# A change to a kernel

A Trainium2 kernel in raw Bass. Each change is traced through the code before it is run; then its result is given, and at the end why.

## The inputs

From the reference program:

~~~python
kernel_name = 'mk_prb_d1_jaxref_r8_70d9e1'
~~~

The reference program's inputs, by name, type and shape:

~~~text
L0_attn_hidden_states: float32 [1, 2048, 256]
L0_attn_Wq: float32 [256, 256]
L0_attn_bq: float32 [256]
L0_attn_Wk: float32 [256, 256]
L0_attn_bk: float32 [256]
L0_attn_Wv: float32 [256, 256]
L0_attn_bv: float32 [256]
L0_attn_Wo: float32 [256, 256]
L0_attn_bo: float32 [256]
L0_ffn_router_w: float32 [8, 256]
L0_ffn_gate_w: float32 [8, 176, 256]
L0_ffn_up_w: float32 [8, 176, 256]
L0_ffn_down_w: float32 [8, 256, 176]
~~~

## The kernel

This version passes the check below. Parts that the changes do not touch are left out, as marked.

~~~python
from contextlib import ExitStack
import concourse.bass as bass
from concourse import mybir
ALU = mybir.AluOpType
ACT = mybir.ActivationFunctionType
AX = mybir.AxisListType
F32 = mybir.dt.float32
BF16 = mybir.dt.bfloat16
F16 = mybir.dt.float16
I32 = mybir.dt.int32
U32 = mybir.dt.uint32
P = 128
S, HID, HEADS = 2048, 256, 16
DH = HID // HEADS
NT = S // P
HC = HID // P
START = -(-S // 10)
RECENT = S // 4
NK = START + RECENT
E, I = 8, 176
IH = I // 2
EPS = 1e-5
SCALE = DH ** -0.5
NSLOT = NT + E - 1
QB = 512
NQB = S // QB
CHUNKS = [(0, P, 0), (P, START - P, 1)] + [
    (START + P * j, P, (S - RECENT) // P + j) for j in range(RECENT // P)]
NCH = len(CHUNKS)
KR = 6 * DH
KM = KR + 2
UNITS = NCH * NQB
RING = 3
VW = 32
CW = 32
LOADS = 6 * 16
ORDER = ("MSMSSSMP" + "MSMSSSMP" + "SMMSSP" + "SMSMSSSMP" + "MSMSSSMP" + "SMMSSSP")
assert (ORDER.count("S"), ORDER.count("M"), ORDER.count("P")) == (UNITS, NT, NCH)
ROUNDS = (HEADS - 4) // RING
XR = 4
EARLY_MAX = 6 * 512
EARLY_TILES = [(0, t) for t in range(NT)] + [(1, t) for t in range(NT // 2)]
TURN_AT = 19
EARLY_AT = {7 + n: (None, n) for n in range(7)}
EARLY_AT.update({14 + n: (7 + 2 * n, 8 + 2 * n) for n in range(7)})
EARLY_AT.update({21: (None, 21), NSLOT: (22, None), NSLOT + 1: (23, None)})
assert sorted(n for pair in EARLY_AT.values() for n in pair if n is not None) == list(range(len(EARLY_TILES)))
C_ID, C_TRI, C_ONE, C_CNT = 0, P, 2 * P, 3 * P
C_REV = C_CNT + NT
C_SLOT = C_REV + E
C_END = C_SLOT + NSLOT
def layer(nc, x_d, wqk_d, wv_d, wo_d, bqk_d, bvo_d, rt_d, gu_d, dn_d, tab_d, const_d,
          q_dram, k_dram, o_dram, sum_dram, recip_dram, sorted_dram, y_dram, out_d):
    with ExitStack() as ctx:
        def sb(name, shape, dt=F32):
            return ctx.enter_context(nc.sbuf_tensor(name, shape, dt))
        def sem(name):
            return ctx.enter_context(nc.semaphore(name))
        x_sb = sb("x_sb", [P, NT, HID])
        xn = sb("xn", [P, NT, HID])
# ... lines 61 to 63 left out
        tab = sb("tab", [P, 2, S])
        wqk = sb("wqk", [P, 4, HC * HID])
        wv = sb("wv", [P, HC * HID])
        wo = sb("wo", [P, HC * HID])
        rt = sb("rt", [P, HC * VW])
        bqk = sb("bqk", [P, 2 * HC])
        bvo = sb("bvo", [P, 2 * HID])
        const = sb("const", [P, C_END])
# ... lines 72 to 80 left out
        v_all = sb("v_all", [P, HEADS * NCH * VW])
# ... lines 82 to 91 left out
        rstd = sb("rstd", [P, NT])
        shift = sb("shift", [P, NT])
# ... lines 94 to 135 left out
        prob = [probs[:, 0, :], dn[:, 0:S], probs[:, 1, :], probs[:, 2, :],
                wqk[:].rearrange("p w n -> p (w n)"), gu[:, 0:S]]
        ps = ctx.enter_context(nc.psum_tensor("ps", [P, 8 * 512], F32))
        def bank(n):
            return ps[:, 512 * n:512 * n + 512]
        turned_neg = ps[0:2 * NT, 2048 - P // 2:2048].bitcast(BF16)
        turn_bank = 4 + (TURN_AT + 1) % 2
        early_turned_neg = ps[0:2 * NT, 512 * turn_bank + 512 - P // 2:512 * turn_bank + 512].bitcast(BF16)
        slot_sums = bank(1)[:, 2 * NT * E:2 * NT * E + NSLOT]
        ident, tri, ones = (const[:, c:c + P] for c in (C_ID, C_TRI, C_ONE))
        x_in = [sem(f"x_in{g}") for g in range(4)]
        x_first = sem("x_first")
        const_in, wqk_in, tab_in = sem("const_in"), sem("wqk_in"), sem("tab_in")
        wv_in, rt_in, gate_up_in, down_in, wo_in = (
            sem(n) for n in ("wv_in", "rt_in", "gate_up_in", "down_in", "wo_in"))
        dve_step = sem("dve_step")
        var_ready, std_ready, xn_ready = sem("var_ready"), sem("std_ready"), sem("xn_ready")
        scale_ready, xn_on_act = sem("scale_ready"), sem("xn_on_act")
        last_xnT_ready = sem("last_xnT_ready")
        xT_in_psum, xnT_ready = sem("xT_in_psum"), sem("xnT_ready")
        logits_ready, logits_read = sem("logits_ready"), sem("logits_read")
        logits_T_ready, logits_T_copied = sem("logits_T_ready"), sem("logits_T_copied")
# ... lines 158 to 166 left out
        ones_ready, id16_ready, iota_ready = sem("ones_ready"), sem("id16_ready"), sem("iota_ready")
# ... lines 168 to 191 left out
        PROJ = [(0, 0, START, 0), (0, S - RECENT, RECENT, START)] + [
            (1, QB * b, QB, QB * b) for b in range(NQB)]
        NPROJ = len(PROJ)
        LAST = NPROJ - 1
        def proj_bank(u, odd):
            at, n = 512 * (5 + 2 * odd if u == 0 else 6 + odd), PROJ[u][2]
            return ps[:, at:at + n]
        V_ORDER = (0, 1, 4, 5, 2, 3)
        def v_bank(c):
            at = 512 * (4, 4, 5, 5, 3, 3)[c] + HID * (c % 2)
            return ps[0:CHUNKS[c][1], at:at + HID]
        def rot_of(u, first):
            return rot[u % 4][:, first:4:2, 0:PROJ[u][2]]
        block = ctx.enter_context(nc.Block())
        @block.sync
        def _(sp):
            xv = x_d.rearrange("(t p) d -> p t d", p=P)
            sp.dma_start(x_sb[:, 0:2, :], xv[:, 0:2, :]).then_inc(x_first, 16)
            for g in range(4):
                t0 = 4 * g if g else 2
                sp.dma_start(x_sb[:, t0:4 * g + 4, :], xv[:, t0:4 * g + 4, :]).then_inc(x_in[g], 16)
                if g == 1:
                    sp.dma_start(const[:], const_d).then_inc(const_in, 16)
                    sp.dma_start(rt[:], rt_d).then_inc(rt_in, 16)
            sp.dma_start(wqk[:, 0:2, :].rearrange("p w n -> p (w n)"), wqk_d).then_inc(wqk_in, 16)
            sp.dma_start(bqk[:], bqk_d).then_inc(wqk_in, 16)
            sp.dma_start(wv[:], wv_d).then_inc(wv_in, 16)
            sp.dma_start(bvo[:], bvo_d.broadcast_to([P, 2 * HID])).then_inc(wv_in, 16)
            sp.dma_start(tab[:].rearrange("p a n -> p (a n)"), tab_d).then_inc(tab_in, 16)
            def store_part(u, part):
                is_q, t0, n, c0 = PROJ[u]
                sp.wait_ge((hi_ready, mid_ready, lo_ready)[part], u + 1)
                dst = (q_dram if is_q else k_dram)[part, :, c0:c0 + n].rearrange("(p two) n -> p two n", two=2)
                sp.dma_start(dst, parts[:, u % 2, part, :, 0:n]).then_inc(parts_stored[u % 2], 16)
            nv = xn_dram.rearrange("(t p) d -> p t d", p=P)
            for g in range(4):
                sp.wait_ge(xn_ready, g + 1)
                if g < 3:
                    sp.wait_ge(xn_on_act, g + 1)
                sp.dma_start(nv[:, 4 * g:4 * g + 4, :], xn[:, 4 * g:4 * g + 4, :]).then_inc(xn_stored, 16)
            sp.dma_start(gu[:], gu_d).then_inc(gate_up_in, 16)
            store_part(0, 0)
            sp.dma_start(dn[0:80, :], dn_d[0:80, :]).then_inc(down_in, 16)
            sp.dma_start(dn[80:IH, :], dn_d[80:IH, :]).then_inc(down_in, 16)
            sp.wait_ge(xs_in[1], 16)
            sp.dma_start(wo[:], wo_d).then_inc(wo_in, 16)
            def load_q(h, slot, part, c0=0, c1=S, done=qk_loaded):
                row, times = ((0, 3), (3, 2), (5, 1))[part]
                sp.dma_start(q_op[slot][DH * row:DH * (row + times), c0:c1],
                             q_dram[part:part + 1, bass.ds(h * DH, DH), c0:c1].rearrange("a d n -> d a n"
                                                                                     ).broadcast_to([DH, times, c1 - c0])
                             ).then_inc(done, 16)
            def load_k(h, slot, part):
                row, parts_of = ((0, 3), (3, 2), (5, 1))[part]
                sp.dma_start(k_op[slot][DH * row:DH * (row + parts_of), :],
                             k_dram[0:parts_of, bass.ds(h * DH, DH), :].rearrange("c d n -> d c n")
                             ).then_inc(qk_loaded, 16)
            def load_head(h, slot):
                for part in range(3):
                    load_q(h, slot, part)
                    load_k(h, slot, part)
            def store_ys(t):
                sp.wait_ge(ys_ready, t + 1)
                sp.dma_start(y_dram[t * P:t * P + P, :], ys[t % XR][:]).then_inc(ys_stored[t % XR], 16)
            def load_q_block(b, done):
                for part in range(3):
                    load_q(0, 0, part, QB * b, QB * b + QB, done)
            for u, part in ((0, 1), (0, 2), (1, 0), (1, 1), (1, 2)):
                store_part(u, part)
            STORE_AT = {2: ((2, 0),), 3: ((2, 1), (2, 2)), 5: ((3, 0),), 6: ((3, 1), (3, 2)), 7: ((4, 0),),
# ... lines 262 to 286 left out
            def load_neg(h, slot):
                sp.wait_ge(neg_copied, h + 1)
                sp.dma_start(q_op[slot][KR:KM, :].rearrange("s (t p) -> s t p", p=P),
                             neg_row[:, slot, :]).then_inc(neg_loaded, 16)
            def store_o(h, slot):
                sp.wait_ge(o_copied, h + 1)
                sp.dma_start(sum_dram[bass.ds(h, 1), :].rearrange("a (b n) -> (a b) n", b=NQB),
                             o_st[slot][DH:P:VW, :]).then_inc(sum_stored, 16)
                for b in range(NQB):
                    sp.dma_start(o_dram[bass.ds(h * DH, DH), QB * b:QB * b + QB],
                                 o_st[slot][VW * b:VW * b + DH, :]).then_inc(o_stored, 16)
                sp.wait_ge(sum_stored, (h + 1) * 16)
                sp.dma_start(sum_c[:, slot, :], sum_dram[bass.ds(h, 1), :].rearrange("a (p f) -> (a p) f", p=P)
                             ).then_inc(sum_in, 16)
            def store_recip(h, slot):
                sp.wait_ge(recip_done, h + 1)
                sp.dma_start(recip_dram[bass.ds(h, 1), :].rearrange("a (p f) -> (a p) f", p=P),
                             recip_c[:, slot, :]).then_inc(recip_stored, 16)
            def head_step(h, k, first=False, load=True, turn=True):
                if load:
                    if not first:
                        sp.wait_ge(scored, h * UNITS)
                    load_head(h + 2, (k + 2) % RING)
                if not first:
                    store_o(h - 1, (k - 1) % RING)
                if turn:
                    load_neg(h + 1, (k + 1) % RING)
                if not first:
                    store_recip(h - 1, (k - 1) % RING)
            def load_attn(h0, h1, done):
                m, p0, p1 = h0 * DH // P, h0 * DH % P, (h1 - 1) * DH % P + DH
                sp.wait_ge(o_stored, 16 * NQB * h1)
                sp.dma_start(attnT[p0:p1, m, :], o_dram[h0 * DH:h1 * DH, :]).then_inc(done, 16)
                sp.wait_ge(recip_stored, 16 * h1)
                for h in range(h0, h1):
                    sp.dma_start(recips[h * DH % P:h * DH % P + DH, m, :],
                                 recip_dram[h:h + 1, :].broadcast_to([DH, S])).then_inc(done, 16)
            load_neg(0, 0)
            for t in range(NSLOT - 2, NSLOT):
# ... lines 326 to 344 left out
            ov = out_d.rearrange("(t p) d -> p t d", p=P)
            for pair in range(NT // 2):
                sp.wait_ge(out_ready, pair + 1)
                sp.dma_start(ov[:, 2 * pair:2 * pair + 2, :], x_sb[:, 2 * pair:2 * pair + 2, :]
                             ).then_inc(out_stored, 16)
            sp.wait_ge(out_stored, 16 * (NT // 2))
        @block.gpsimd
        def _(pool):
            for n in range(RING):
                pool.memset(k_op[n][KR:KM, :], 1.0).then_inc(ones_ready, 1)
                pool.wait_ge(ones_ready, n + 1)
            pool.iota(lane, [[1, P]], base=0, channel_multiplier=0).then_inc(iota_ready, 1)
            pool.wait_ge(iota_ready, 1)
            pool.iota(token_id[:], [[P, NT]], base=0, channel_multiplier=1).then_inc(iota_ready, 1)
            pool.wait_ge(iota_ready, 2)
            pool.tensor_copy(lane16, lane).then_inc(iota_ready, 1)
            pool.wait_ge(iota_ready, 3)
            pool.memset(v_all[:], 1.0).then_inc(ones_ready, 1)
            pool.wait_ge(ones_ready, RING + 1)
            def gather(t):
                if t >= XR:
                    pool.wait_ge(xs_turned, t - XR + 1)
                pool.indirect_dma_start(
                    out=xs[t % XR], out_offset=None, in_=xn_dram,
                    in_offset=bass.IndirectOffsetOnAxis(ap=token_of[:, t:t + 1], axis=0)
                ).then_inc(xs_in[t % XR], 16)
            def copy_v(h, slot):
                pool.tensor_copy(v_op[slot][:], v_all[:, bass.ds(h * (NCH * VW), NCH * VW)]
                                 ).then_inc(v_loaded, 1)
            pool.wait_ge(xn_stored, 16 * 4)
            pool.wait_ge(token_ready, 1)
            for t in range(NSLOT):
                gather(t)
                if t == 6:
                    pool.wait_ge(v_read, NCH)
                    for h in range(RING):
                        copy_v(h, h)
            pool.wait_ge(route_ready, 1)
            pool.wait_ge(lo_ready, NPROJ)
            for n in range(XR):
                pool.wait_ge(ys_stored[n], 16 * len(range(n, NSLOT, XR)))
            pool.wait_ge(wv_in, 32)
            def gather_result(t):
                pool.indirect_dma_start(
                    out=y_tok[:, t, :], out_offset=None, in_=y_dram,
                    in_offset=bass.IndirectOffsetOnAxis(ap=row_of[:, t:t + 1], axis=0)
                ).then_inc(gathered, 16)
                pool.tensor_tensor(x_sb[:, t, :], x_sb[:, t, :], bvo[:, HID:2 * HID], ALU.add
                                   ).then_inc(residual_ready, 1)
            for h in range(RING, HEADS):
                pool.wait_ge(pv_done, (h - 2) * NCH)
                copy_v(h, h % RING)
                for t in range(2 * (h - RING), min(2 * (h - RING) + 2, NT)):
                    gather_result(t)
        @block.tensor
        def _(pe):
            def turn_pair(pair):
                b = pair % 4
                if pair >= 4:
                    pe.wait_ge(xnT_ready, pair - 3)
                if pair % 2 == 0 or pair == NT // 2 - 1:
                    pe.wait_ge(xn_ready, pair // 2 + 1)
                else:
                    pe.wait_ge(xn_on_act, pair // 2 + 1)
                for m in range(HC):
                    for j in range(2):
                        ins = pe.transpose(bank(b)[:, 256 * m + P * j:256 * m + P * j + P],
                                           xn[:, 2 * pair + j, P * m:P * m + P], ident)
                ins.then_inc(xT_in_psum, 1)
            def logits_part(b, m):
                return pe.matmul(bank(6)[VW * b:VW * b + VW, :], rt[:, VW * m:VW * m + VW],
                                 xnT[:, m, QB * b:QB * b + QB], start=m == 0, stop=m == HC - 1)
            def project_v(c):
                rows, tile = CHUNKS[c][1:]
                for m in range(HC):
                    ins = pe.matmul(v_bank(c), xnT[:, m, P * tile:P * tile + rows],
                                    wv[:, HID * m:HID * m + HID], start=m == 0, stop=m == HC - 1)
                ins.then_inc(v_in_psum, 1)
            def project(u, odds=(0, 1)):
                is_q, t0, n, _ = PROJ[u]
                for odd in odds:
                    if u >= 2:
                        pe.wait_ge(proj_read, 2 * (u - 1) + odd + 1)
                    for m in range(HC):
                        ins = pe.matmul(proj_bank(u, odd),
                                        wqk[:, is_q, HID * m + P * odd:HID * m + P * odd + P],
                                        xnT[:, m, t0:t0 + n], start=m == 0, stop=m == HC - 1)
                    ins.then_inc(proj_ready, 1)
            pe.wait_ge(const_in, 16)
            for pair in range(NT // 2):
                turn_pair(pair)
                if pair == 1:
                    pe.wait_ge(wqk_in, 32)
                    pe.wait_ge(xnT_ready, 1)
                    project(0)
                if pair == 3:
                    pe.wait_ge(rt_in, 16)
                    pe.wait_ge(xnT_ready, 2)
                    for m in range(HC):
                        logits_part(0, m)
            pe.wait_ge(wv_in, 32)
            project_v(V_ORDER[0])
            for b in range(1, NQB):
                pe.wait_ge(xnT_ready, min(2 * b + 2, NT // 2 - 1))
            pe.wait_ge(last_xnT_ready, 1)
            for m in range(HC):
                for b in range(1, NQB):
                    ins = logits_part(b, m)
            ins.then_inc(logits_T_ready, 1)
            project_v(V_ORDER[1])
            pe.wait_ge(logits_T_copied, 1)
            pe.wait_ge(proj_read, 2)
            for j in range(QB // P):
                ins = pe.transpose(bank(7)[:, P * j:P * j + P], logits_T[:, P * j:P * j + P], ident)
            ins.then_inc(logits_ready, 1)
            for c in V_ORDER[2:4]:
                project_v(c)
            pe.wait_ge(hot_ready, 1)
            pe.matmul(bank(1)[:, 0:NT * E], before_me, hot[:], start=True, stop=False)
# ... lines 464 to 467 left out
            pe.wait_ge(logits_read, 1)
            project(1)
            for c in V_ORDER[4:]:
                project_v(c)
            pe.wait_ge(slot_ready, 1)
            for t in range(NT):
                pe.wait_ge(lane_ready, t + 1)
                ins = pe.matmul(slot_sums, at_lane[:, t, :], token_in_slot[:, t, :],
                                start=t == 0, stop=t == NT - 1)
            ins.then_inc(slots_summed, 1)
            for u in (2, 3):
                project(u)
            def turn_rows(t):
                slot = t % XR
                pe.wait_ge(xs_in[slot], (t // XR + 1) * 16)
                if t > 0:
                    pe.wait_ge(xsT_ready, t)
                for m in range(HC):
                    ins = pe.transpose(bank(2)[:, P * m:P * m + P], xs[slot][:, P * m:P * m + P], ident)
                ins.then_inc(xs_turned, 1)
            expert_of = {}
            def load_expert(t):
                expert_of[t] = pe.value_load(expert[0:1, bass.ds(t, 1)], min_val=0, max_val=E - 1)
            def gate_up(t, b, free=True):
                e = expert_of[t]
                pe.wait_ge(xsT_ready, t + 1)
                if free:
                    pe.wait_ge(hid_done, t - 1)
                for m in range(HC):
                    ins = pe.matmul(bank(b)[:, 0:2 * I], xsT[b][:, P * m:P * m + P],
                                    gu[:, bass.ds(e * (HC * 2 * I) + 2 * I * m, 2 * I)],
                                    start=m == 0, stop=m == HC - 1)
                ins.then_inc(gu_done, 1)
            def down(t, b, free=True):
                e = expert_of.pop(t)
                pe.wait_ge(hidT_ready, t + 1)
                if free:
                    pe.wait_ge(ys_ready, t - 1)
                else:
                    pe.wait_ge(v_read, (2, 6)[t])
                for m in range(2):
                    ins = pe.matmul(bank(4 + b)[:, 0:HID], hidT[b][:, P * m:P * m + P],
                                    dn[:, bass.ds(e * (2 * HID) + HID * m, HID)],
                                    start=m == 0, stop=m == 1)
                ins.then_inc(down_done, 1)
            def turn_hidden(t, b):
                pe.wait_ge(hid_done, t + 1)
                if t > 0:
                    pe.wait_ge(hidT_ready, t)
                else:
                    pe.wait_ge(v_read, 4)
                for m in range(2):
                    ins = pe.transpose(bank(3)[0:IH, P * m:P * m + P], hid[b][:, IH * m:IH * m + IH], ident)
                ins.then_inc(hid_turned, 1)
            def early_max_tile(n):
                h, t = EARLY_TILES[n]
                if n:
                    pe.wait_ge(max_reduced, n)
                if n == NT:
                    pe.wait_ge(qk_loaded, 2 * LOADS)
                if h == 0 and t in (4, 8, 12):
                    pe.wait_ge(q_late[t // 4 - 1], 3 * 16)
                for c0, w in ((0, 512), (512, NK - 512)):
                    ins = pe.matmul(ps[:, EARLY_MAX + c0:EARLY_MAX + c0 + w], q_op[h][0:KR, P * t:P * t + P],
                                    k_op[h][0:KR, c0:c0 + w], start=True, stop=True)
                ins.then_inc(max_scored, 1)
# ... lines 534 to 546 left out
            def turn_neg(h, slot, into=turned_neg):
                pe.wait_ge(neg_ready, h + 1)
                pe.transpose(into, neg[:, slot, :], id16[:]).then_inc(neg_turned, 1)
# ... lines 550 to 578 left out
            PROJECT_IN = {0: (4, 1), 1: (LAST, 0), 2: (LAST, 1)}
# ... lines 580 to 588 left out
            def pv(h, c, slot, head0=False):
                rows = CHUNKS[c][1]
                pe.wait_ge(exp_done, h * UNITS + NQB * (c + 1))
                if c == 0:
                    pe.wait_ge(v_loaded, h + 1)
                    if not head0:
                        pe.wait_ge(o_copied, h)
                for b in range(NQB):
                    ins = pe.matmul(bank(7)[VW * b:VW * b + VW, :], v_op[slot][0:rows, VW * c:VW * c + VW],
                                    prob[c][0:rows, QB * b:QB * b + QB],
                                    start=c == 0, stop=c == NCH - 1)
                ins.then_inc(pv_done, 1)
            def head_step(h, k, first=False, rest_of_next=True, start_after=True):
                u = j = p = 0
                for what in ORDER:
# ... lines 604 to 631 left out
                    else:
# ... lines 633 to 636 left out
                        p += 1
            pe.wait_ge(ones_ready, RING + 1)
            pe.wait_ge(hidT_ready, NSLOT)
            head_step(0, 0, first=True)
# ... lines 641 to 646 left out
            def out_tile(t, m):
                pe.wait_ge(attn_ready, NQB * m + t // 4 + 1)
                ins = pe.matmul(ps[:, HID * t:HID * t + HID], attnT[:, m, P * t:P * t + P],
                                wo[:, HID * m:HID * m + HID], start=m == 0 and t % 2 == 0,
                                stop=m == HC - 1, skip_group_check=True)
                if m == HC - 1 and t % 2 == 1:
                    ins.then_inc(out_proj, 1)
# ... lines 654 to 662 left out
        def _(dve):
            steps = [0]
            def step(ins):
                steps[0] += 1
                ins.then_inc(dve_step, 1)
            def settle():
                dve.wait_ge(dve_step, steps[0])
            def moments(g):
                for t in range(4 * g, 4 * g + 4):
                    if t == 0:
                        dve.wait_ge(x_first, 16)
                    elif t == 2 or t % 4 == 0:
                        dve.wait_ge(x_in[g], 16)
                    step(dve.bn_stats(stats[:, t, :], x_sb[:, t, :]))
                settle()
                for t in range(4 * g, 4 * g + 4):
                    step(dve.bn_aggr(mv[:, t, :], stats[:, t, :]))
                settle()
                dve.tensor_scalar(var[:, 4 * g:4 * g + 4], mv[:, 4 * g:4 * g + 4, 1], EPS, None,
                                  ALU.add).then_inc(var_ready, 1)
            def normalize(g):
                dve.wait_ge(std_ready, g + 1)
                step(dve.reciprocal(rstd[:, 4 * g:4 * g + 4], std[:, 4 * g:4 * g + 4]))
                settle()
                dve.scalar_tensor_tensor(shift[:, 4 * g:4 * g + 4], mv[:, 4 * g:4 * g + 4, 0], -1.0,
                                         rstd[:, 4 * g:4 * g + 4], ALU.mult, ALU.mult).then_inc(scale_ready, 1)
                for t in range(4 * g, 4 * g + (2 if g < 3 else 4)):
                    ins = dve.tensor_scalar(xn[:, t, :], x_sb[:, t, :], mv[:, t, 0:1], rstd[:, t:t + 1],
                                            ALU.subtract, ALU.mult)
                ins.then_inc(xn_ready, 1)
            step(dve.memset(tiles_upto[:], 0.0))
            moments(0)
            for g in range(1, 4):
                moments(g)
                normalize(g - 1)
            normalize(3)
            dve.wait_ge(const_in, 16)
            dve.tensor_copy(id16[:], ident).then_inc(id16_ready, 1)
            step(dve.tensor_tensor(before_me, tri, ones, ALU.subtract))
            step(dve.tensor_scalar(later[:].rearrange("p (e t) -> p e t", e=E),
                                   const[:, C_CNT:C_CNT + NT].rearrange("p (a t) -> p a t", a=1
                                                                        ).broadcast_to([P, E, NT]),
                                   0.0, None, ALU.is_gt))
            step(dve.tensor_scalar(same_token[:].rearrange("p (t e) -> p t e", t=NT),
                                   const[:, C_REV:C_REV + E].rearrange("p (a e) -> p a e", a=1
                                                                       ).broadcast_to([P, NT, E]),
                                   float(E), None, ALU.is_lt))
            dve.wait_ge(xT_in_psum, NT // 2)
            dve.tensor_copy(xnT[:, :, S - 2 * P:S], bank(3).rearrange("p (m n) -> p m n", m=HC)
                            ).then_inc(last_xnT_ready, 1)
            def over_odds(u, fn):
                t0, n = PROJ[u][1:3]
                return tab[:, fn:fn + 1, t0:t0 + n].broadcast_to([P, 2, n])
            def times_cos(u):
                dve.wait_ge(proj_read, 2 * (u + 1))
                dve.tensor_tensor(rot_of(u, 0), rot_of(u, 1), over_odds(u, 0), ALU.mult).then_inc(cos_ready, 1)
            def times_sin(u):
                dve.wait_ge(cos_ready, u + 1)
                dve.tensor_tensor(rot_of(u, 1), rot_of(u, 1), over_odds(u, 1), ALU.mult).then_inc(sin_ready, 1)
            def turn(u):
                n, r = PROJ[u][2], rot[u % 4]
                dve.wait_ge(sin_ready, u + 1)
                dve.tensor_tensor(r[:, 0, 0:n], r[:, 0, 0:n], r[:, 3, 0:n], ALU.subtract
                                  ).then_inc(turned_ready, 1)
                dve.tensor_tensor(r[:, 2, 0:n], r[:, 2, 0:n], r[:, 1, 0:n], ALU.add
                                  ).then_inc(turned_ready, 1)
            dve.wait_ge(tab_in, 16)
            times_cos(0)
            times_sin(0)
            turn(0)
            logits = bank(7).rearrange("p (j b w) -> p j b w", b=NQB, w=VW)[:, :, :, 0:E]
            def by_block(name):
                return te[name][:].rearrange("p (b j) e -> p j b e", b=NQB)
# ... lines 736 to 738 left out
            step(dve.tensor_tensor(by_block("best"), logits,
                                   tk["top"][:].rearrange("p (b j a) -> p j b a", b=NQB, a=1
                                                          ).broadcast_to([P, QB // P, NQB, E]), ALU.is_equal))
            settle()
            step(dve.tensor_tensor_scan(te["count"][:].rearrange("p t e -> p (t e)"), same_token[:],
# ... lines 744 to 781 left out
                def over_slots(ap):
                    return ap.rearrange("p (t a) -> p t a", a=1).broadcast_to([P, NT, NSLOT])
# ... lines 784 to 795 left out
            def second_best():
                step(dve.tensor_reduce(tk["second"][:], te["rest"][:], AX.X, ALU.max))
                settle()
                dve.tensor_tensor(tk["gap"][:], tk["second"][:], tk["top"][:], ALU.subtract
                                  ).then_inc(gap_ready, 1)
            def copy_token_of():
                dve.wait_ge(slots_summed, 1)
                dve.tensor_copy(token_of[:], slot_sums).then_inc(token_ready, 1)
            def experts():
                ends = tiles_upto[:, 1:E].rearrange("p (a e) -> p a e", a=1)
                step(dve.tensor_tensor(
                    past[:], ends.broadcast_to([P, NSLOT, E - 1]),
                    const[:, C_SLOT:C_SLOT + NSLOT].rearrange("p (s a) -> p s a", a=1
                                                              ).broadcast_to([P, NSLOT, E - 1]), ALU.is_le))
                settle()
                step(dve.tensor_reduce(expert_f[:], past[:], AX.X, ALU.add))
                settle()
                dve.tensor_copy(expert[:], expert_f[:]).then_inc(expert_ready, 1)
            def weights():
                dve.wait_ge(ratio_ready, 1)
                step(dve.tensor_scalar(tk["denom"][:], tk["ratio"][:], 1.0, None, ALU.add))
                settle()
                step(dve.reciprocal(tk["weight"][:], tk["denom"][:]))
            def rest(u):
                n = PROJ[u][2]
                dve.wait_ge(turned_ready, 2 * (u + 1))
                dve.wait_ge(hi_ready, u + 1)
                dve.tensor_tensor(rot_of(u, 1), rot_of(u, 0), parts[:, u % 2, 0, :, 0:n],
                                  ALU.subtract).then_inc(rest_ready, 1)
            def lowest(u):
                n = PROJ[u][2]
                dve.wait_ge(mid_ready, u + 1)
                dve.tensor_tensor(parts[:, u % 2, 2, :, 0:n], rot_of(u, 1), parts[:, u % 2, 1, :, 0:n],
                                  ALU.subtract).then_inc(lo_ready, 1)
            v_view = v_all[:].rearrange("p (h c w) -> p h c w", h=HEADS, c=NCH)
            def add_bv(n):
                c = V_ORDER[n]
                rows = CHUNKS[c][1]
                dve.wait_ge(v_in_psum, n // 2 * 2 + 2)
                dve.tensor_tensor(v_view[0:rows, :, c, 0:DH], v_bank(c).rearrange("p (h d) -> p h d", h=HEADS),
                                  bvo[0:rows, 0:HID].rearrange("p (h d) -> p h d", h=HEADS),
                                  ALU.add).then_inc(v_read, 1)
            route()
            slot_of_tokens()
            second_best()
            copy_token_of()
            experts()
            dve.wait_ge(ones_ready, RING + 1)
            dve.wait_ge(wv_in, 32)
            for n in range(NCH):
                add_bv(n)
            rest(0)
            times_cos(1)
            times_sin(1)
            lowest(0)
            turn(1)
            times_cos(2)
            def early_reduce_tile(n):
                h, t = EARLY_TILES[n]
                dve.wait_ge(max_scored, n + 1)
                dve.tensor_reduce(mx[:, h, t:t + 1], ps[:, EARLY_MAX:EARLY_MAX + NK], AX.X, ALU.max
                                  ).then_inc(max_reduced, 1)
            def reduce_tile(h, t, slot):
                dve.wait_ge(max_scored, h * NT + t + 1)
                at = 1024 * (t % 2)
                dve.tensor_reduce(mx[:, slot, t:t + 1], ps[:, at:at + NK], AX.X, ALU.max
                                  ).then_inc(max_reduced, 1)
            def negate(h, slot):
                dve.wait_ge(max_reduced, (h + 1) * NT)
                dve.tensor_scalar(neg[:, slot, 0:NT], mx[:, slot, :], -1.0, None, ALU.mult
                                  ).then_inc(neg_hi, 1)
                dve.wait_ge(neg_hi, h + 1)
                dve.scalar_tensor_tensor(neg[:, slot, NT:2 * NT], mx[:, slot, :], -1.0,
                                         neg[:, slot, 0:NT], ALU.mult, ALU.subtract
                                         ).then_inc(neg_ready, 1)
            def copy_neg(h, slot, early=False, early0=False):
                dve.wait_ge(neg_turned, h + 1)
                if not early:
                    dve.wait_ge(neg_loaded, (h - 2) * 16)
                dve.tensor_copy(neg_row[:, slot, :], early_turned_neg if early0 else turned_neg
                                ).then_inc(neg_copied, 1)
# ... lines 877 to 936 left out
            def invert(h, slot):
                dve.wait_ge(sum_in, (h + 1) * 16)
                if not (isinstance(h, int) and h == 0):
                    dve.wait_ge(recip_stored, h * 16)
                dve.reciprocal(recip_c[:, slot, :], sum_c[:, slot, :]).then_inc(recip_done, 1)
# ... lines 942 to 962 left out
            def divide(m, p0, p1, b, done=None):
                rows = slice(p0, p1)
                cols = slice(QB * b, QB * b + QB)
                ins = dve.tensor_tensor(attnT[rows, m, cols], attnT[rows, m, cols], recips[rows, m, cols],
                                        ALU.mult)
                if done is not None:
                    ins.then_inc(done, 1)
# ... lines 970 to 974 left out
            for t in range(NT):
                dve.scalar_tensor_tensor(x_sb[:, t, :], y_tok[:, t, :], tk["weight"][:, t:t + 1],
                                         x_sb[:, t, :], ALU.mult, ALU.add).then_inc(y_added, 1)
            invert(14, 2)
            dve.wait_ge(attn_in[1], 16 * (1 + HEADS // 2 - 2))
# ... lines 980 to 989 left out
            for pair in range(NT // 2):
                dve.wait_ge(out_proj, pair + 1)
                both = x_sb[:, 2 * pair:2 * pair + 2, :].rearrange("p t d -> p (t d)")
                dve.tensor_tensor(both, bank(pair), both, ALU.add).then_inc(out_ready, 1)
        @block.scalar
        def _(act):
            def root(g):
                act.wait_ge(var_ready, g + 1)
                act.activation(std[:, 4 * g:4 * g + 4], var[:, 4 * g:4 * g + 4], ACT.Sqrt
                               ).then_inc(std_ready, 1)
            def copy_xT(pair):
                act.wait_ge(xT_in_psum, pair + 1)
                act.copy(xnT[:, :, 2 * P * pair:2 * P * pair + 2 * P],
                         bank(pair % 4).rearrange("p (m n) -> p m n", m=HC)).then_inc(xnT_ready, 1)
            def normalize(g):
                act.wait_ge(scale_ready, g + 1)
                for t in range(4 * g + 2, 4 * g + 4):
                    ins = act.activation(xn[:, t, :], x_sb[:, t, :], ACT.Identity, bias=shift[:, t:t + 1],
                                         scale=rstd[:, t:t + 1])
                ins.then_inc(xn_on_act, 1)
            def biased(u, odd):
                is_q, _, n, _ = PROJ[u]
                col = HC * is_q + odd
                act.wait_ge(proj_ready, 2 * u + odd + 1)
                if u in (2, 3):
                    act.wait_ge(xn_stored, 16 * 4)
                if u >= 4:
                    act.wait_ge(lo_ready, u - 3)
                act.activation(rot[u % 4][:, 1 + 2 * odd, 0:n], proj_bank(u, odd), ACT.Identity,
                               bias=bqk[:, col:col + 1], scale=1.0).then_inc(proj_read, 1)
            root(0)
            for g in range(1, 4):
                root(g)
                normalize(g - 1)
                copy_xT(2 * g - 2)
                copy_xT(2 * g - 1)
            copy_xT(6)
            act.wait_ge(wqk_in, 32)
            for odd in range(2):
                biased(0, odd)
            act.wait_ge(logits_T_ready, 1)
            act.copy(logits_T[:], bank(6)).then_inc(logits_T_copied, 1)
            def highest(u):
                n = PROJ[u][2]
                act.wait_ge(turned_ready, 2 * (u + 1))
                if u >= 2:
                    act.wait_ge(parts_stored[u % 2], 48 * (u // 2))
                act.copy(parts[:, u % 2, 0, :, 0:n], rot_of(u, 0)).then_inc(hi_ready, 1)
            def middle(u):
                n = PROJ[u][2]
                act.wait_ge(rest_ready, u + 1)
                act.copy(parts[:, u % 2, 1, :, 0:n], rot_of(u, 1)).then_inc(mid_ready, 1)
            def copy_rows(t):
                b = t % 2
                act.wait_ge(xs_turned, t + 1)
                if t >= 2:
                    act.wait_ge(gu_done, t - 1)
                act.copy(xsT[b], bank(2)[:, 0:HC * P]).then_inc(xsT_ready, 1)
            def copy_hidden(t):
                act.wait_ge(hid_turned, t + 1)
                if t >= 2:
                    act.wait_ge(down_done, t - 1)
                act.copy(hidT[t % 2], bank(3)[0:IH, 0:2 * P]).then_inc(hidT_ready, 1)
            BIASED_IN = {0: (4, 1), 2: (LAST, 0), 3: (LAST, 1)}
            HIGH_IN = {2: 2, 5: 3, 7: 4, 12: LAST}
            MID_IN = {1: 1, 3: 2, 6: 3, 8: 4, 13: LAST}
            def expert_step(s):
                b = s % 2
                if s < NSLOT:
                    act.wait_ge(gu_done, s + 1)
                    if s >= 2:
                        act.wait_ge(half_done, s - 1)
                    act.activation(th[b], bank(b)[:, 0:I], ACT.Tanh, scale=0.5).then_inc(tanh_done, 1)
                if s + 2 < NSLOT:
                    copy_rows(s + 2)
# ... lines 1065 to 1094 left out
            def copy_o(h, slot):
                act.wait_ge(pv_done, (h + 1) * NCH)
                if not (isinstance(h, int) and h == 0):
                    act.wait_ge(o_stored, h * (16 * NQB))
                act.copy(o_st[slot][:], bank(7)).then_inc(o_copied, 1)
            def head_step(h, k, first=False):
                for u in range(UNITS):
                    c, b = divmod(u, NQB)
                    rows = CHUNKS[c][1]
                    if b == 0 and not first:
                        act.wait_ge(pv_done, h * NCH + (c + 1 - NCH))
                    act.wait_ge(scored, h * UNITS + u + 1)
                    act.activation(prob[c][0:rows, QB * b:QB * b + QB], bank(4 + u % RING)[0:rows, :],
                                   ACT.Exp, scale=SCALE).then_inc(exp_done, 1)
                    if u == NQB and not first:
                        copy_o(h - 1, (k - 1) % RING)
# ... lines 1111 to 1118 left out
def _tables():
# ... lines 1120 to 1124 left out
    tab = np.stack([np.tile(cos, (P // (DH // 2), 1)), np.tile(sin, (P // (DH // 2), 1))], axis=1)
    const = np.zeros((P, C_END), f)
# ... lines 1127 to 1133 left out
def kernel(L0_attn_hidden_states, L0_attn_Wq, L0_attn_bq, L0_attn_Wk, L0_attn_bk, L0_attn_Wv, L0_attn_bv,
# ... lines 1135 to 1139 left out
    def turned(w):
        w = np.asarray(w)
        return w.T.reshape(HC, P, -1).transpose(1, 0, 2).reshape(P, -1)
    def column(b):
        return np.asarray(b).reshape(HC, P).T
# ... lines 1145 to 1148 left out
    tab, const = _tables()
# ... lines 1150 to 1164 left out
    ins = [nc.dram_tensor(n, a.shape, F32, kind="ExternalInput").ap() for n, a in arrays.items()]
    scratch = [nc.dram_tensor(n, shape, dt, kind="Internal").ap() for n, shape, dt in (
# ... lines 1167 to 1170 left out
    out = nc.dram_tensor("out", (S, HID), F32, kind="ExternalOutput").ap()
# ... lines 1172 to 1175 left out
~~~

## The check

Each version is built for the chip and then run in the instruction-level simulator with its race detector on. The run must end, and the outputs must be finite and agree with the reference within bounds. A version can fail by a data race, a semaphore race, a deadlock, NaN or inf, wrong values, a read of memory that it has not written, or a refusal by the build. The simulator fills memory that was never written with NaN and refuses most reads of bytes that still belong to an earlier tile.

## Change 1, to the kernel above

~~~diff
--- before.py
+++ after.py
@@ -39,6 +39,8 @@
 ROUNDS = (HEADS - 4) // RING
 XR = 4
 EARLY_MAX = 6 * 512
+ON_DVE = (1, 1, 2, 2)
+ON_ACT = [sum(4 - n for n in ON_DVE[:g]) for g in range(5)]
 EARLY_TILES = [(0, t) for t in range(NT)] + [(1, t) for t in range(NT // 2)]
 TURN_AT = 19
 EARLY_AT = {7 + n: (None, n) for n in range(7)}
@@ -145,7 +147,8 @@
         ident, tri, ones = (const[:, c:c + P] for c in (C_ID, C_TRI, C_ONE))
         x_in = [sem(f"x_in{g}") for g in range(4)]
         x_first = sem("x_first")
-        const_in, wqk_in, tab_in = sem("const_in"), sem("wqk_in"), sem("tab_in")
+        ident_in, const_in, wk_in, wq_in = (sem(n) for n in ("ident_in", "const_in", "wk_in", "wq_in"))
+        key_tab_in, tab_in = sem("key_tab_in"), sem("tab_in")
         wv_in, rt_in, gate_up_in, down_in, wo_in = (
             sem(n) for n in ("wv_in", "rt_in", "gate_up_in", "down_in", "wo_in"))
         dve_step = sem("dve_step")
@@ -210,14 +213,18 @@
             for g in range(4):
                 t0 = 4 * g if g else 2
                 sp.dma_start(x_sb[:, t0:4 * g + 4, :], xv[:, t0:4 * g + 4, :]).then_inc(x_in[g], 16)
-                if g == 1:
-                    sp.dma_start(const[:], const_d).then_inc(const_in, 16)
-                    sp.dma_start(rt[:], rt_d).then_inc(rt_in, 16)
-            sp.dma_start(wqk[:, 0:2, :].rearrange("p w n -> p (w n)"), wqk_d).then_inc(wqk_in, 16)
-            sp.dma_start(bqk[:], bqk_d).then_inc(wqk_in, 16)
+                if g == 0:
+                    sp.dma_start(const[:, C_ID:C_ID + P], const_d[:, C_ID:C_ID + P]).then_inc(ident_in, 16)
+            sp.dma_start(rt[:], rt_d).then_inc(rt_in, 16)
+            sp.dma_start(wqk[:, 0, :], wqk_d[:, 0:HC * HID]).then_inc(wk_in, 16)
+            sp.dma_start(bqk[:], bqk_d).then_inc(wk_in, 16)
+            sp.dma_start(const[:, C_TRI:C_END], const_d[:, C_TRI:C_END]).then_inc(const_in, 16)
             sp.dma_start(wv[:], wv_d).then_inc(wv_in, 16)
+            tab_v = tab_d.rearrange("p (a n) -> p a n", a=2)
+            for c0, c1 in ((0, START), (S - RECENT, S)):
+                sp.dma_start(tab[:, :, c0:c1], tab_v[:, :, c0:c1]).then_inc(key_tab_in, 16)
             sp.dma_start(bvo[:], bvo_d.broadcast_to([P, 2 * HID])).then_inc(wv_in, 16)
-            sp.dma_start(tab[:].rearrange("p a n -> p (a n)"), tab_d).then_inc(tab_in, 16)
+            sp.dma_start(wqk[:, 1, :], wqk_d[:, HC * HID:2 * HC * HID]).then_inc(wq_in, 16)
             def store_part(u, part):
                 is_q, t0, n, c0 = PROJ[u]
                 sp.wait_ge((hi_ready, mid_ready, lo_ready)[part], u + 1)
@@ -226,14 +233,14 @@
             nv = xn_dram.rearrange("(t p) d -> p t d", p=P)
             for g in range(4):
                 sp.wait_ge(xn_ready, g + 1)
-                if g < 3:
-                    sp.wait_ge(xn_on_act, g + 1)
+                sp.wait_ge(xn_on_act, ON_ACT[g + 1])
                 sp.dma_start(nv[:, 4 * g:4 * g + 4, :], xn[:, 4 * g:4 * g + 4, :]).then_inc(xn_stored, 16)
             sp.dma_start(gu[:], gu_d).then_inc(gate_up_in, 16)
             store_part(0, 0)
             sp.dma_start(dn[0:80, :], dn_d[0:80, :]).then_inc(down_in, 16)
             sp.dma_start(dn[80:IH, :], dn_d[80:IH, :]).then_inc(down_in, 16)
             sp.wait_ge(xs_in[1], 16)
+            sp.dma_start(tab[:, :, START:S - RECENT], tab_v[:, :, START:S - RECENT]).then_inc(tab_in, 16)
             sp.dma_start(wo[:], wo_d).then_inc(wo_in, 16)
             def load_q(h, slot, part, c0=0, c1=S, done=qk_loaded):
                 row, times = ((0, 3), (3, 2), (5, 1))[part]
@@ -350,17 +357,17 @@
             sp.wait_ge(out_stored, 16 * (NT // 2))
         @block.gpsimd
         def _(pool):
+            pool.memset(v_all[:], 1.0).then_inc(ones_ready, 1)
+            pool.wait_ge(ones_ready, 1)
             for n in range(RING):
                 pool.memset(k_op[n][KR:KM, :], 1.0).then_inc(ones_ready, 1)
-                pool.wait_ge(ones_ready, n + 1)
+                pool.wait_ge(ones_ready, n + 2)
             pool.iota(lane, [[1, P]], base=0, channel_multiplier=0).then_inc(iota_ready, 1)
             pool.wait_ge(iota_ready, 1)
             pool.iota(token_id[:], [[P, NT]], base=0, channel_multiplier=1).then_inc(iota_ready, 1)
             pool.wait_ge(iota_ready, 2)
             pool.tensor_copy(lane16, lane).then_inc(iota_ready, 1)
             pool.wait_ge(iota_ready, 3)
-            pool.memset(v_all[:], 1.0).then_inc(ones_ready, 1)
-            pool.wait_ge(ones_ready, RING + 1)
             def gather(t):
                 if t >= XR:
                     pool.wait_ge(xs_turned, t - XR + 1)
@@ -402,10 +409,10 @@
                 b = pair % 4
                 if pair >= 4:
                     pe.wait_ge(xnT_ready, pair - 3)
-                if pair % 2 == 0 or pair == NT // 2 - 1:
-                    pe.wait_ge(xn_ready, pair // 2 + 1)
-                else:
-                    pe.wait_ge(xn_on_act, pair // 2 + 1)
+                g = pair // 2
+                if pair % 2 == 0:
+                    pe.wait_ge(xn_ready, g + 1)
+                pe.wait_ge(xn_on_act, ON_ACT[g] + 2 - ON_DVE[g] if pair % 2 == 0 else ON_ACT[g + 1])
                 for m in range(HC):
                     for j in range(2):
                         ins = pe.transpose(bank(b)[:, 256 * m + P * j:256 * m + P * j + P],
@@ -430,20 +437,23 @@
                                         wqk[:, is_q, HID * m + P * odd:HID * m + P * odd + P],
                                         xnT[:, m, t0:t0 + n], start=m == 0, stop=m == HC - 1)
                     ins.then_inc(proj_ready, 1)
-            pe.wait_ge(const_in, 16)
-            for pair in range(NT // 2):
+            pe.wait_ge(ident_in, 16)
+            turn_pair(0)
+            turn_pair(1)
+            pe.wait_ge(rt_in, 16)
+            pe.wait_ge(xnT_ready, 2)
+            for m in range(HC):
+                logits_part(0, m)
+            turn_pair(2)
+            pe.wait_ge(wk_in, 32)
+            project(0)
+            turn_pair(3)
+            pe.wait_ge(wv_in, 16)
+            project_v(V_ORDER[0])
+            turn_pair(4)
+            project_v(V_ORDER[1])
+            for pair in range(5, NT // 2):
                 turn_pair(pair)
-                if pair == 1:
-                    pe.wait_ge(wqk_in, 32)
-                    pe.wait_ge(xnT_ready, 1)
-                    project(0)
-                if pair == 3:
-                    pe.wait_ge(rt_in, 16)
-                    pe.wait_ge(xnT_ready, 2)
-                    for m in range(HC):
-                        logits_part(0, m)
-            pe.wait_ge(wv_in, 32)
-            project_v(V_ORDER[0])
             for b in range(1, NQB):
                 pe.wait_ge(xnT_ready, min(2 * b + 2, NT // 2 - 1))
             pe.wait_ge(last_xnT_ready, 1)
@@ -451,7 +461,6 @@
                 for b in range(1, NQB):
                     ins = logits_part(b, m)
             ins.then_inc(logits_T_ready, 1)
-            project_v(V_ORDER[1])
             pe.wait_ge(logits_T_copied, 1)
             pe.wait_ge(proj_read, 2)
             for j in range(QB // P):
@@ -475,6 +484,7 @@
                 ins = pe.matmul(slot_sums, at_lane[:, t, :], token_in_slot[:, t, :],
                                 start=t == 0, stop=t == NT - 1)
             ins.then_inc(slots_summed, 1)
+            pe.wait_ge(wq_in, 16)
             for u in (2, 3):
                 project(u)
             def turn_rows(t):
@@ -674,6 +684,7 @@
                     elif t == 2 or t % 4 == 0:
                         dve.wait_ge(x_in[g], 16)
                     step(dve.bn_stats(stats[:, t, :], x_sb[:, t, :]))
+            def variance(g):
                 settle()
                 for t in range(4 * g, 4 * g + 4):
                     step(dve.bn_aggr(mv[:, t, :], stats[:, t, :]))
@@ -686,15 +697,22 @@
                 settle()
                 dve.scalar_tensor_tensor(shift[:, 4 * g:4 * g + 4], mv[:, 4 * g:4 * g + 4, 0], -1.0,
                                          rstd[:, 4 * g:4 * g + 4], ALU.mult, ALU.mult).then_inc(scale_ready, 1)
-                for t in range(4 * g, 4 * g + (2 if g < 3 else 4)):
+                for t in range(4 * g, 4 * g + ON_DVE[g]):
                     ins = dve.tensor_scalar(xn[:, t, :], x_sb[:, t, :], mv[:, t, 0:1], rstd[:, t:t + 1],
                                             ALU.subtract, ALU.mult)
                 ins.then_inc(xn_ready, 1)
             step(dve.memset(tiles_upto[:], 0.0))
             moments(0)
-            for g in range(1, 4):
-                moments(g)
-                normalize(g - 1)
+            variance(0)
+            normalize(0)
+            moments(1)
+            variance(1)
+            moments(2)
+            normalize(1)
+            variance(2)
+            moments(3)
+            normalize(2)
+            variance(3)
             normalize(3)
             dve.wait_ge(const_in, 16)
             dve.tensor_copy(id16[:], ident).then_inc(id16_ready, 1)
@@ -726,7 +744,7 @@
                                   ).then_inc(turned_ready, 1)
                 dve.tensor_tensor(r[:, 2, 0:n], r[:, 2, 0:n], r[:, 1, 0:n], ALU.add
                                   ).then_inc(turned_ready, 1)
-            dve.wait_ge(tab_in, 16)
+            dve.wait_ge(key_tab_in, 32)
             times_cos(0)
             times_sin(0)
             turn(0)
@@ -849,6 +867,7 @@
             times_sin(1)
             lowest(0)
             turn(1)
+            dve.wait_ge(tab_in, 16)
             times_cos(2)
             def early_reduce_tile(n):
                 h, t = EARLY_TILES[n]
@@ -1003,10 +1022,9 @@
                          bank(pair % 4).rearrange("p (m n) -> p m n", m=HC)).then_inc(xnT_ready, 1)
             def normalize(g):
                 act.wait_ge(scale_ready, g + 1)
-                for t in range(4 * g + 2, 4 * g + 4):
-                    ins = act.activation(xn[:, t, :], x_sb[:, t, :], ACT.Identity, bias=shift[:, t:t + 1],
-                                         scale=rstd[:, t:t + 1])
-                ins.then_inc(xn_on_act, 1)
+                for t in range(4 * g + ON_DVE[g], 4 * g + 4):
+                    act.activation(xn[:, t, :], x_sb[:, t, :], ACT.Identity, bias=shift[:, t:t + 1],
+                                   scale=rstd[:, t:t + 1]).then_inc(xn_on_act, 1)
             def biased(u, odd):
                 is_q, _, n, _ = PROJ[u]
                 col = HC * is_q + odd
@@ -1018,13 +1036,21 @@
                 act.activation(rot[u % 4][:, 1 + 2 * odd, 0:n], proj_bank(u, odd), ACT.Identity,
                                bias=bqk[:, col:col + 1], scale=1.0).then_inc(proj_read, 1)
             root(0)
-            for g in range(1, 4):
-                root(g)
-                normalize(g - 1)
-                copy_xT(2 * g - 2)
-                copy_xT(2 * g - 1)
+            normalize(0)
+            copy_xT(0)
+            root(1)
+            copy_xT(1)
+            normalize(1)
+            root(2)
+            copy_xT(2)
+            copy_xT(3)
+            normalize(2)
+            root(3)
+            copy_xT(4)
+            normalize(3)
+            copy_xT(5)
             copy_xT(6)
-            act.wait_ge(wqk_in, 32)
+            act.wait_ge(wk_in, 32)
             for odd in range(2):
                 biased(0, odd)
             act.wait_ge(logits_T_ready, 1)
~~~

### Trace

1. The hunks in order.
- Constants: `ON_DVE`, `ON_ACT`.
- Semaphores: `wqk_in` splits into `wk_in` and `wq_in`; `ident_in` and `key_tab_in` are new.
- SP loads: `const`, `wqk` and `tab` are cut into pieces; `bvo` goes after the key table; the middle of `tab` goes after `xs_in[1]`.
- SP stores of `xn`: new `xn_on_act` counts.
- Pool: the `v_all` memset moves first, with `ones_ready` renumbered.
- PE `turn_pair`: new waits.
- PE start: new order of `logits_part`, `project(0)` and `project_v`, with `wv_in` awaited at 16.
- PE: `wq_in` before `project(2)`.
- DVE: `moments` and `variance` are split and reordered; `normalize` uses `ON_DVE`; `key_tab_in` and `tab_in` waits.
- ACT: one `xn_on_act` increment per tile, a new order, and `wk_in`.

2. Constants. `ON_ACT` = [0, 3, 6, 8, 10]. ACT tiles are 1–3, 5–7, 10–11 and 14–15. DVE tiles are 0, 4, 8–9 and 12–13. Together these cover all 16 tiles once.

3. `turn_pair` waits.
- Pair 0: `xn_ready` 1 and `xn_on_act` 0+2-1 = 1, which covers tiles 0 and 1.
- Pair 1: count 3, covering tiles 2 and 3.
- Pair 2: `xn_ready` 2 and count 4, covering tiles 4 and 5.
- Pair 4: `xn_ready` 3 (tiles 8, 9) and count 6.
- Pair 7: count 10.

All increments of `xn_on_act` come from ACT in tile order, and its queue is strict FIFO. SP's `sp.wait_ge(xn_on_act, ON_ACT[g + 1])` uses 3, 6, 8, 10. The counts cover every tile.

4. Can the new ACT, DVE and PE orders block one another? DVE `normalize(0)` needs `std_ready` 1, from `root(0)`, which needs only `variance(0)`. ACT `copy_xT(0)` needs pair 0, which needs tiles 0 and 1. `root(1)` needs `variance(1)`, which DVE reaches without any PE event. `normalize(1)` on ACT needs scale 2, after `moments(2)` and `root(1)`. PE pair 2 needs ACT count 4, issued before `copy_xT(2)`. `root(2)` follows DVE `variance(2)`; scale 3 follows `root(2)`; `root(3)` follows `variance(3)`. PE pairs 4 to 7 need `xnT_ready` 1 to 4, all from copies ahead of them. No cycle appears.

5. DVE statistics. The `settle()` moved into `variance`, so `bn_aggr(mv` still waits for all earlier `step` increments, including `moments` of a later group. `normalize(g)` reads `mv[g]` after the second `settle()` of `variance(g)`. `variance(2)` follows `normalize(1)` but touches other columns of `mv`. This closes.

6. `const`. DVE waits only `const_in`, yet `dve.tensor_copy(id16[:], ident)` reads the columns loaded under `ident_in`. Is there an order? PE has `pe.wait_ge(ident_in, 16)` before pair 0. ACT `copy_xT(0)` waits `xT_in_psum` 1 and stands before `root(3)`. DVE `normalize(3)` waits `std_ready` 4, and the `id16` copy is after it. The chain ident_in → PE → ACT → DVE orders the read. `tri`, `ones`, `C_CNT` and `C_REV` come under `const_in`.

7. `wqk` and `bqk`. `project(0)` reads `wqk[:, 0`, with `pe.wait_ge(wk_in, 32)`; two DMAs raise it, so 32 is the full total. ACT also waits 32 before `bqk`. `project(1)` has `PROJ[1][0]` = 0, the key half, and needs no query weights. `project(2)` follows `wq_in` 16, raised by one DMA.

8. `tab`. `key_tab_in` 32 is the total of two DMAs covering 0:205 and 1536:2048, exactly what units 0 and 1 read. Unit 2 reads 0:512, behind `dve.wait_ge(tab_in, 16)`. The middle load waits for `xs_in[1]`, which needs the second gather and thus `copy_token_of`; that precedes the `tab_in` wait, so DVE does not block it. `tab_d` was copied against a two-dimensional view, so its rearrangement to `p a n` fits.

9. Pool. The `v_all` memset makes `ones_ready` 1 and the three `k_op` memsets make 2, 3 and 4, each awaited as `n + 2`. The printed outside waits are `RING + 1` = 4, the full total. Any wait at a lower count in the omitted lines cannot be judged.

10. PE banks in the new order. `turn_pair` uses banks 0–3 with `xnT_ready` gating reuse. `logits_part(0)` uses bank 6, `project(0)` banks 5 and 7 (columns 0:205), and `project_v(0)` and `project_v(1)` the two halves of bank 4. The second V chunk's start clears bits of bank 4 only after the first chunk's two matmuls have ended; the data stays. Inputs are `xnT` columns 0:205, within pair 0, behind `xnT_ready` 2. `logits_part(0)` reads 0:512, behind the same count. This is sound.

11. `wv`. Before, PE used `pe.wait_ge(wv_in, 32)`. Now it has `pe.wait_ge(wv_in, 16)` and then reads `wv[:, HID * m:HID * m + HID]`. What raises `wv_in`? `sp.dma_start(wv[:], wv_d).then_inc(wv_in, 16)`, then after two `tab` pieces `sp.dma_start(bvo[:], bvo_d.broadcast_to(...)).then_inc(wv_in, 16)`. SP issues both with no wait between, so both can be in flight on one semaphore, whose final value is 32.

12. Does queue order make the first 16 belong to `wv`? The Trainium skill on DMA says completion is not FIFO per issuing engine, since each DMA is split over up to 16 engines that finish independently. It also warns that with two DMAs in flight on one semaphore, a wait for the first 16 can pass on the second's increments while the first has not fully landed. Here some of the +1s may come from `bvo`, so 16 does not identify `wv`.

13. Does another wait on PE cover `wv`? Before `project_v(V_ORDER[0])` PE has waited on `ident_in`, `rt_in`, `wk_in`, `xnT_ready`, `xn_ready` and `xn_on_act`. None is raised after `wv` completes, and no printed wait ahead of these increments on the engines that raise them concerns `wv_in`. The DVE and Pool waits on 32 come later. PE has no later printed wait on `wv_in` before `project_v(V_ORDER[1])` either. So the wait can be met by different increments, and the read of `wv` is unordered with its write on such a schedule.

14. Weighing. The new shared DMA semaphores in the diff are awaited at their totals (`wk_in` 32, `key_tab_in` 32). Parts of `route`, `expert_step`, `head_step` and other omitted lines are not seen. The one finding is the partial wait on `wv_in`. The values would probably be right in a run where `wv` lands early, but the race detector should object to a threshold of 16 that either DMA's increments can help reach. The unordered access to `wv` follows from that wait, so the semaphore race is expected to be reported first, with a data race on `wv` as the second possibility.

Verdict before the run: it fails with a semaphore race (chance of passing: 17 in 100).

### Result

The version failed with a semaphore race.

~~~text
SemaphoreRace: PE (I-742) waits for semaphore $111 wv_in >= 16, which can be met by SP (I-62) (incremented it to 16) and also by SP (I-65) (incremented it to 32): on hardware the wait may pass after either.
~~~

## Trying a fix

Step 11 found this: `$111 wv_in >= 16` is PE's wait (I-742) before `project_v`, and SP's I-62 and I-65 are the `wv` and `bvo` loads sharing that semaphore. `bvo` needs its own, so 16 names `wv` alone; both printed waits for 32, on DVE and Pool, must follow.

~~~diff
--- before.py
+++ after.py
@@ -149,5 +149,5 @@
         x_first = sem("x_first")
         ident_in, const_in, wk_in, wq_in = (sem(n) for n in ("ident_in", "const_in", "wk_in", "wq_in"))
-        key_tab_in, tab_in = sem("key_tab_in"), sem("tab_in")
+        key_tab_in, tab_in, bvo_in = sem("key_tab_in"), sem("tab_in"), sem("bvo_in")
         wv_in, rt_in, gate_up_in, down_in, wo_in = (
             sem(n) for n in ("wv_in", "rt_in", "gate_up_in", "down_in", "wo_in"))
@@ -224,5 +224,5 @@
             for c0, c1 in ((0, START), (S - RECENT, S)):
                 sp.dma_start(tab[:, :, c0:c1], tab_v[:, :, c0:c1]).then_inc(key_tab_in, 16)
-            sp.dma_start(bvo[:], bvo_d.broadcast_to([P, 2 * HID])).then_inc(wv_in, 16)
+            sp.dma_start(bvo[:], bvo_d.broadcast_to([P, 2 * HID])).then_inc(bvo_in, 16)
             sp.dma_start(wqk[:, 1, :], wqk_d[:, HC * HID:2 * HC * HID]).then_inc(wq_in, 16)
             def store_part(u, part):
@@ -391,5 +391,5 @@
             for n in range(XR):
                 pool.wait_ge(ys_stored[n], 16 * len(range(n, NSLOT, XR)))
-            pool.wait_ge(wv_in, 32)
+            pool.wait_ge(bvo_in, 16)
             def gather_result(t):
                 pool.indirect_dma_start(
@@ -860,5 +860,5 @@
             experts()
             dve.wait_ge(ones_ready, RING + 1)
-            dve.wait_ge(wv_in, 32)
+            dve.wait_ge(bvo_in, 16)
             for n in range(NCH):
                 add_bv(n)
~~~

With `wv_in` ending at 16, only the `wv` load can meet PE's wait. DVE and Pool wait for `bvo_in` at its full 16 before they read `bvo`; DVE's V results are ordered behind `wv` through `v_in_psum`. The risks are a wait for `wv_in` 32 in a left-out line, which would deadlock, and a second fault in the changed loads or the reordered engines that this race hid. The printed orders show none, so passing is likely. Chance of passing: 85 in 100.

The patched version passed the check.

The run confirms that `wv_in`, counting only the `wv` load, no longer draws the race, and the check finds no second fault behind it; the patched version was not run on a chip. The patch cures the fault and keeps the early V projection, at the price of one semaphore. No left-out wait for `wv_in` at 32 blocked the run. The four edits were run together, so none is proven alone.

## Why change 1 failed

A wait names one DMA only when no other increment in flight can help to meet it. The Trainium skill on DMA gives the ground: a DMA's engines finish independently, and two DMAs in flight on one semaphore can fill a count before the first has landed. Before the change, PE's threshold of 32 needed both loads in full. With the lowered wait a chip could read stale `wv` and project wrong V values (not run).

The trace in hindsight. The forecast was right for the right cause. Steps 11 to 13 decided it and hold. Recounted, `ON_ACT` is [0, 3, 6, 8, 10], and `wk_in` 32 and `key_tab_in` 32 are full totals, as steps 2 and 14 say. The patched version keeps those waits and passes in the simulator, which settles the doubts over the `xn_on_act` counts, the new order of PE, ACT and DVE, and `ones_ready` there, which step 9 had left open. Step 5 is false in one detail: in the new order no `bn_aggr` stands after `moments` of a later group, since `variance(1)` comes before `moments(2)` and `variance(2)` before `moments(3)`. It is the `settle()` in `normalize(1)` and `normalize(2)` that also waits for the later group's `moments`; the conclusion of the step is not affected. The data race on `wv` named as second was not reported; the patched version removes its cause.

To carry over. When a wait on a semaphore shared by several DMAs stands below their total, check whether a DMA that the wait does not count can be in flight together with those it counts; if so, the count does not say which load has landed.
